# A change to a kernel

A Trainium2 kernel in Tile for eight cores. Each change is traced through the code before it is run; then its result is given, and at the end why.

## The inputs

From the reference program:

~~~python
kernel_name = 'mk_decoder_postln_d1_seqx_r2_e2dfc6'
~~~

The reference program's inputs, by name, type and shape, before any split over the cores:

~~~text
x: bfloat16 [2, 2048, 512]
ctx_1024: bfloat16 [2, 77, 512]
mask_Bx1x1xS2_ff0: bfloat16 [2, 1, 1, 77]
L0_attn_Wqkv: bfloat16 [1536, 512]
L0_attn_Wout: bfloat16 [512, 512]
L0_attn_bout: bfloat16 [512]
L0_xattn_Wq: bfloat16 [512, 512]
L0_xattn_bq: bfloat16 [512]
L0_xattn_Wk: bfloat16 [512, 512]
L0_xattn_bk: bfloat16 [512]
L0_xattn_Wv: bfloat16 [512, 512]
L0_xattn_bv: bfloat16 [512]
L0_xattn_Wo: bfloat16 [512, 512]
L0_xattn_bo: bfloat16 [512]
L0_ffn_w1: bfloat16 [8, 512, 256]
L0_ffn_b1: bfloat16 [8, 256]
L0_ffn_w2: bfloat16 [8, 256, 512]
L0_ffn_b2: bfloat16 [8, 512]
L0_ffn_centroids: bfloat16 [8, 512]
L0_ffn_w_route: bfloat16 [8, 512]
~~~

## The kernel

This version passes the check below.

~~~python
import concourse.bass as bass
from concourse import mybir
FP = mybir.dt.float32
BF = mybir.dt.bfloat16
AF = mybir.ActivationFunctionType
ALU = mybir.AluOpType
AX = mybir.AxisListType
GROUPS = [list(range(8))]
SCALE = 32.0 ** -0.5
EPS = 1e-5
NR = 4
def input_shard_spec():
    return {
        "x": ("hbm", None, None),
        "ctx_1024": ("hbm", None, None),
        "mask_Bx1x1xS2_ff0": ("hbm", None, None, None),
    }
def kernel(tc, ins, outs):
    nc = tc.nc
    out = outs[0]
    x = ins["x"]
    hg = nc.sync.partition_id() // 2
    bat_pe = nc.tensor.partition_id() % 2
    with (
        tc.tile_pool(name="w", bufs=1) as wp,
        tc.tile_pool(name="ld", bufs=2) as ld,
        tc.tile_pool(name="pt", bufs=5) as ptp,
        tc.tile_pool(name="wk", bufs=2) as wk,
        tc.tile_pool(name="dr", bufs=1, space=bass.MemoryType.DRAM) as dr,
        tc.tile_pool(name="sps", bufs=2, space=bass.MemoryType.PSUM) as sps,
        tc.tile_pool(name="ops", bufs=1, space=bass.MemoryType.PSUM) as ops,
        tc.tile_pool(name="qps", bufs=1, space=bass.MemoryType.PSUM) as qps,
        tc.tile_pool(name="mps", bufs=2, space=bass.MemoryType.PSUM) as mps,
    ):
        def misc(shape, dt=FP):
            return mps.tile(shape, dt, name="m", tag="m")
        def qbank(shape, dt=FP):
            return qps.tile(shape, dt, name="q", tag="q")
        xin = [ld.tile([128, 4, 512], BF, name="xin") for r in range(NR)]
        xr = x.rearrange("o (r i p) d -> p (o r) i d", p=128, i=4)
        nc.scalar.dma_start(out=xin[0][:], in_=xr[:, 0, :, :])
        wqkv = wp.tile([128, 3, 512], BF, name="wqkv")
        wr_ = ins["L0_attn_Wqkv"].rearrange("(s c) d -> c s d", s=3)
        nc.sync.dma_start(out=wqkv[:], in_=wr_[bass.ds(hg * 128, 128), :, :])
        nc.sync.dma_start(out=xin[1][:], in_=xr[:, 1, :, :])
        wout = wp.tile([128, 4, 512], BF, name="wout")
        nc.sync.dma_start(out=wout[:], in_=ins["L0_attn_Wout"].rearrange("(k p) n -> p k n", p=128))
        ctx = wp.tile([128, 512], BF, name="ctx")
        nc.sync.dma_start(out=ctx[:77], in_=ins["ctx_1024"].rearrange("b k d -> (b k) d"))
        mrow = wp.tile([1, 77], BF, name="mrow")
        nc.sync.dma_start(out=mrow[:], in_=ins["mask_Bx1x1xS2_ff0"].rearrange("b o u k -> (b o u) k"))
        brow = wp.tile([24, 128], BF, name="brow")
        nc.sync.dma_start(out=brow[0:4], in_=ins["L0_xattn_bq"].rearrange("(g p) -> g p", p=128))
        nc.sync.dma_start(out=brow[4:8], in_=ins["L0_xattn_bk"].rearrange("(g p) -> g p", p=128))
        nc.sync.dma_start(out=brow[8:24], in_=ins["L0_ffn_b1"].rearrange("e (f p) -> (e f) p", p=128))
        for r in range(2, NR):
            nc.sync.dma_start(out=xin[r][:], in_=xr[:, r, :, :])
        wmat = {}
        for n in ("Wk", "Wv", "Wq", "Wo"):
            wmat[n] = wp.tile([128, 4, 512], BF, name="x" + n)
            nc.sync.dma_start(out=wmat[n][:], in_=ins["L0_xattn_" + n].rearrange("(k p) n -> p k n", p=128))
        bcr = wp.tile([128, 3, 512], BF, name="bcr")
        for i, n in enumerate(("L0_attn_bout", "L0_xattn_bv", "L0_xattn_bo")):
            nc.sync.dma_start(out=bcr[:, i, :], in_=ins[n].rearrange("(o d) -> o d", o=1).to_broadcast([128, 512]))
        xres = wp.tile([128, NR, 512], BF, name="xres")
        xsrc = x.rearrange("b (r j t) d -> t (b r) j d", r=NR, j=4)
        nc.sync.dma_start(out=xres[:], in_=xsrc[:, :, bass.ds(hg, 1), :])
        b2 = wp.tile([8, 512], BF, name="b2")
        nc.sync.dma_start(out=b2[:], in_=ins["L0_ffn_b2"][:, :])
        cr = wp.tile([8, 2, 512], BF, name="cr")
        nc.sync.dma_start(out=cr[:, 0, :], in_=ins["L0_ffn_centroids"][:, :])
        nc.sync.dma_start(out=cr[:, 1, :], in_=ins["L0_ffn_w_route"][:, :])
        w1 = wp.tile([128, 8, 4, 256], BF, name="w1")
        w2 = wp.tile([128, 8, 2, 512], BF, name="w2")
        for e in range(0, 8, 2):
            nc.sync.dma_start(out=w1[:, e:e + 2], in_=ins["L0_ffn_w1"][e:e + 2].rearrange("e (k p) h -> p e k h", p=128))
        for e in range(0, 8, 4):
            nc.sync.dma_start(out=w2[:, e:e + 4], in_=ins["L0_ffn_w2"][e:e + 4].rearrange("e (k p) d -> p e k d", p=128))
        ident = wp.tile([128, 128], BF, name="ident")
        tri = wp.tile([128, 128], BF, name="tri")
        mhalf = wp.tile([128, 1], FP, name="mhalf")
        nc.vector.memset(ident[:], 1.0)
        nc.vector.memset(tri[:], 1.0)
        nc.gpsimd.affine_select(ident[:], ident[:], pattern=[[1, 128]], compare_op=ALU.is_equal, fill=0.0, base=0, channel_multiplier=-1)
        nc.gpsimd.affine_select(tri[:], tri[:], pattern=[[1, 128]], compare_op=ALU.is_ge, fill=0.0, base=0, channel_multiplier=-1)
        qblk = [wp.tile([128, 4, 4, 128], BF, name=f"qblk{i}") for i in range(2)]
        nc.vector.memset(qblk[0][:], 0.0)
        nc.gpsimd.memset(mhalf[:], -0.5)
        nc.gpsimd.memset(qblk[1][:], 0.0)
        def transpose_to(dst, srcs, bank, eng=None):
            p, m = srcs[0].shape[0], srcs[0].shape[-1]
            ps = bank([128, len(srcs), 128], BF)
            for i, s in enumerate(srcs):
                nc.tensor.transpose(ps[:m, i, :p], s, ident[:p, :p])
            (eng or nc.vector.tensor_copy)(dst, ps[:m, :, :p])
        wT = wp.tile([128, 3, 4, 128], BF, name="wT")
        kT, vN = [], []
        def qkv(r):
            bank = misc if r == 0 else qbank
            xT = ld.tile([128, 4, 512], BF, name="xT")
            for i in range(4):
                transpose_to(xT[:, :, 128 * i:128 * i + 128], [xin[r][:, i, 128 * k:128 * k + 128] for k in range(4)],
                             (misc, qbank)[i % 2] if r == 0 else qbank, nc.scalar.copy if r == 0 and i % 2 else None)
            if r == 0:
                for s in range(3):
                    transpose_to(wT[:, s], [wqkv[:, s, 128 * k:128 * k + 128] for k in range(4)],
                                 (misc, qbank)[s % 2], nc.scalar.copy if s % 2 else None)
            ps = bank([128, 512])
            for k in range(4):
                nc.tensor.matmul(ps[:], wT[:, 1, k, :], xT[:, k, :], start=k == 0, stop=k == 3)
            t = wp.tile([128, 512], BF, name=f"k_{r}")
            nc.vector.tensor_copy(t[:], ps[:])
            kT.append(t)
            ps = (misc if r == 0 else qbank)([128, 512])
            for k in range(4):
                nc.tensor.matmul(ps[:], wT[:, 0, k, :], xT[:, k, :], start=k == 0, stop=k == 3)
            if r == 0:
                src = ps
            else:
                src = ld.tile([128, 512], BF, name="qtmp", bufs=1)
                nc.vector.tensor_copy(src[:], ps[:])
            for h in range(4):
                cp = nc.scalar.copy if r == 0 and h % 2 else nc.vector.tensor_copy
                cp(qblk[r % 2][32 * h:32 * h + 32, :, h, :], src[32 * h:32 * h + 32].rearrange("p (t q) -> p t q", t=4))
            ps = qbank([128, 4, 128])
            for i in range(4):
                for k in range(4):
                    nc.tensor.matmul(ps[:, i, :], xT[:, k, 128 * i:128 * i + 128], wT[:, 2, k, :], start=k == 0, stop=k == 3)
            t = wp.tile([128, 4, 4, 33], BF, name=f"v_{r}")
            nc.gpsimd.memset(t[:, :, :, 32:33], 1.0)
            nc.vector.tensor_copy(t[:, :, :, 0:32], ps[:].rearrange("p i (h d) -> p i h d", h=4))
            vN.append(t)
        aT = [wp.tile([128, 4, 2, 128], BF, name=f"aT{r}") for r in range(NR)]
        recv = [wp.tile([128, 8, 128], BF, name=f"recv{r}") for r in range(NR)]
        fin = [wp.tile([128, 512], BF, name=f"fin{r}") for r in range(NR)]
        every = [dr.tile([8, 128, 512], BF, name=f"every{r}") for r in range(NR)]
        def attn_round(r):
            units = []
            for qb in (2 * r, 2 * r + 1):
                blk = [(2 * qb + 1, 1), (2 * qb, 1), (2 * qb, 0)] + [(kt, t) for kt in range(2 * qb) for t in range(2)]
                units += [(qb, kt, t, n == 0, n == len(blk) - 1) for n, (kt, t) in enumerate(blk)]
            O = None
            for n in range(0, len(units), 2):
                S = sps.tile([128, 2, 4, 128], FP, name="S", tag="S")
                Pt = ptp.tile([128, 2, 4, 128], BF, name="P")
                for u, (qb, kt, t, first, last) in enumerate(units[n:n + 2]):
                    nc.tensor.matmul(S[:, u].rearrange("p h q -> p (h q)"), kT[kt // 4][:, 128 * (kt % 4):128 * (kt % 4) + 128],
                                     qblk[r % 2][:, 2 * (qb % 2) + t].rearrange("p h q -> p (h q)"), start=True, stop=True)
                nc.scalar.activation(Pt[:], S[:], AF.Exp, scale=SCALE)
                for u, (qb, kt, t, first, last) in enumerate(units[n:n + 2]):
                    if kt == 2 * qb + t:
                        nc.gpsimd.tensor_tensor(Pt[:, u], Pt[:, u], tri[:, None, :].to_broadcast([128, 4, 128]), ALU.mult)
                for u, (qb, kt, t, first, last) in enumerate(units[n:n + 2]):
                    if first:
                        O = ops.tile([128, 2, 4, 33], FP, name="O")
                    for h in range(4):
                        nc.tensor.matmul(O[:, t, h, :], Pt[:, u, h, :], vN[kt // 4][:, kt % 4, h, :],
                                         start=first and h == 0, stop=last, skip_group_check=True)
                    if last:
                        rc = wk.tile([128, 2, 4], FP, name="rc")
                        nc.vector.reciprocal(rc[:], O[:, :, :, 32])
                        an = wk.tile([128, 2, 4, 32], BF, name="an")
                        nc.vector.tensor_tensor(an[:], O[:, :, :, 0:32], rc[:, :, :, None].to_broadcast([128, 2, 4, 32]), ALU.mult)
                        ps = qbank([128, 2, 128], BF)
                        for w in range(2):
                            nc.tensor.transpose(ps[:, w, :], an[:, w].rearrange("p h d -> p (h d)"), ident[:])
                        j0 = 2 * (qb % 2)
                        nc.vector.tensor_copy(aT[r][:, j0:j0 + 2], ps[:, :, None, :].to_broadcast([128, 2, 2, 128]))
        kxb = wp.tile([128, 4, 4, 77], BF, name="kxb")
        vx = wp.tile([128, 16, 33], BF, name="vx")
        mb = wp.tile([128, 1], FP, name="mb")
        bcol = wp.tile([128, 24], FP, name="bcol")
        woutT = wp.tile([128, 4, 512], BF, name="woutT")
        wrT = wp.tile([128, 4, 16], BF, name="wrT")
        identf = wp.tile([1, 1], FP, name="identf")
        def prep():
            nc.gpsimd.memset(kxb[:], 0.0)
            nc.gpsimd.memset(identf[:], 1.0)
            for k in range(4):
                transpose_to(woutT[:, k, :].rearrange("p (a b) -> p a b", a=4), [wout[:, o, 128 * k:128 * k + 128] for o in range(4)], misc)
            ps = misc([128, 24], BF)
            nc.tensor.transpose(ps[:], brow[:], ident[:24, :24])
            nc.vector.tensor_copy(bcol[:], ps[:])
            ctxT = wk.tile([128, 4, 77], BF, name="ctxT", bufs=1)
            transpose_to(ctxT[:], [ctx[:77, 128 * k:128 * k + 128] for k in range(4)], misc)
            ps = misc([128, 4, 77])
            for g in range(4):
                for k in range(4):
                    nc.tensor.matmul(ps[:, g, :], wmat["Wk"][:, k, 128 * g:128 * g + 128], ctxT[:, k], start=k == 0, stop=k == 3)
            for q in range(4):
                rows = slice(32 * q, 32 * q + 32)
                nc.vector.tensor_tensor(kxb[rows, :, q, :], ps[rows], bcol[rows, 4:8, None].to_broadcast([32, 4, 77]), ALU.add)
            ps = misc([128, 512])
            for k in range(4):
                nc.tensor.matmul(ps[:77], ctxT[:, k, :], wmat["Wv"][:, k, :], start=k == 0, stop=k == 3)
            nc.gpsimd.memset(vx[:, :, 32:33], 1.0)
            nc.vector.tensor_tensor(vx[:77, :, 0:32], ps[:77].rearrange("p (h d) -> p h d", h=16),
                                    bcr[:77, 1].rearrange("p (h d) -> p h d", h=16), ALU.add)
            ms = wk.tile([1, 77], FP, name="ms")
            mm = wk.tile([1, 1], FP, name="mm")
            nc.vector.tensor_scalar(ms[:], mrow[:], -1e9, None, ALU.mult)
            nc.vector.tensor_reduce(mm[:], ms[:], AX.X, ALU.max)
            ms2 = wk.tile([1, 77], FP, name="ms2")
            nc.vector.tensor_scalar(ms2[:], ms[:], mm[:], None, ALU.subtract)
            ps = misc([128, 1])
            nc.tensor.transpose(ps[:77, :], ms2[:], identf[:1, :1])
            nc.vector.tensor_copy(mb[:77], ps[:77])
            crn = wk.tile([8, 2, 512], BF, name="crn", bufs=1)
            sq = wk.tile([8, 512], FP, name="sq", bufs=1)
            ss = wk.tile([8, 1], FP, name="ss")
            nc.vector.tensor_tensor(sq[:], cr[:, 0, :], cr[:, 0, :], ALU.mult)
            nc.vector.tensor_reduce(ss[:], sq[:], AX.X, ALU.add)
            nc.vector.tensor_scalar(ss[:], ss[:], 1e-24, None, ALU.max)
            ci = wk.tile([8, 1], FP, name="ci")
            nc.gpsimd.tensor_tensor(ci[:], ss[:], mhalf[:8], ALU.pow)
            nc.vector.tensor_scalar(crn[:, 0, :], cr[:, 0, :], ci[:], None, ALU.mult)
            nc.vector.tensor_copy(crn[:, 1, :], cr[:, 1, :])
            ps = misc([128, 4, 2, 8], BF)
            for k in range(4):
                for u in range(2):
                    nc.tensor.transpose(ps[:, k, u, :], crn[:, u, 128 * k:128 * k + 128], ident[:8, :8])
            nc.vector.tensor_copy(wrT[:], ps[:].rearrange("p k u e -> p k (u e)"))
        def layernorm(y, st, *dsts):
            bs = wk.tile([128, 6], FP, name="bs")
            nc.vector.bn_stats(bs[:], y)
            nc.vector.bn_aggr(st[:, 0:2], bs[:])
            ve = wk.tile([128, 1], FP, name="ve")
            nc.vector.tensor_scalar(ve[:], st[:, 1:2], EPS, None, ALU.add)
            nc.gpsimd.tensor_tensor(st[:, 2:3], ve[:], mhalf[:], ALU.pow)
            for dst in dsts:
                nc.vector.tensor_scalar(dst, y, st[:, 0:1], st[:, 2:3], ALU.subtract, ALU.mult)
        def post_a(r):
            R = recv[r][:].rearrange("p (g b) t -> p g b t", b=2)
            xrb = wk.tile([128, 512], FP, name="xrb")
            nc.gpsimd.tensor_tensor(xrb[:], xres[:, r], bcr[:, 0], ALU.add)
            ps = misc([128, 512])
            for g in range(4):
                nc.tensor.matmul(ps[:], R[:, g, bass.ds(bat_pe, 1), :].rearrange("p o t -> p (o t)"), woutT[:, g, :], start=g == 0, stop=g == 3)
            y = wk.tile([128, 512], FP, name="y")
            nc.vector.tensor_tensor(y[:], ps[:], xrb[:], ALU.add)
            x1 = wk.tile([128, 512], BF, name="x1")
            x1b = y
            st = wk.tile([128, 4], FP, name="st")
            layernorm(y[:], st, x1[:], x1b[:])
            x1T = wk.tile([128, 4, 128], BF, name="x1T")
            transpose_to(x1T[:], [x1[:, 128 * k:128 * k + 128] for k in range(4)], misc)
            nc.gpsimd.tensor_tensor(x1b[:], x1b[:], bcr[:, 2], ALU.add)
            ps = misc([128, 4, 128])
            for g in range(4):
                for k in range(4):
                    nc.tensor.matmul(ps[:, g, :], wmat["Wq"][:, k, 128 * g:128 * g + 128], x1T[:, k, :], start=k == 0, stop=k == 3)
            qx = wk.tile([128, 4, 128], BF, name="qx")
            nc.vector.tensor_tensor(qx[:], ps[:], bcol[:, 0:4, None].to_broadcast([128, 4, 128]), ALU.add)
            ax = wk.tile([128, 4, 4, 32], BF, name="ax")
            Px = wk.tile([128, 4, 4, 128], BF, name="Px")
            for g in range(4):
                S = misc([128, 4, 128])
                for q in range(4):
                    nc.tensor.matmul(S[:77, q, :], kxb[:, g, q, :], qx[:, g, :], start=True, stop=True)
                nc.scalar.activation(Px[:77, g], S[:77], AF.Exp, bias=mb[:77, 0:1], scale=SCALE)
            for gp in range(2):
                O = misc([128, 2, 4, 33])
                for gg in range(2):
                    for q in range(4):
                        g = 2 * gp + gg
                        nc.tensor.matmul(O[:, gg, q, :], Px[:77, g, q, :], vx[:77, 4 * g + q, :], start=True, stop=True)
                rx = wk.tile([128, 2, 4], FP, name="rx")
                nc.vector.reciprocal(rx[:], O[:, :, :, 32])
                nc.vector.tensor_tensor(ax[:, 2 * gp:2 * gp + 2], O[:, :, :, 0:32], rx[:, :, :, None].to_broadcast([128, 2, 4, 32]), ALU.mult)
            axT = wk.tile([128, 4, 128], BF, name="axT")
            transpose_to(axT[:], [ax[:, g].rearrange("p q d -> p (q d)") for g in range(4)], misc)
            ps = misc([128, 512])
            for g in range(4):
                nc.tensor.matmul(ps[:], axT[:, g, :], wmat["Wo"][:, g, :], start=g == 0, stop=g == 3)
            y = wk.tile([128, 512], FP, name="y2", bufs=NR)
            nc.vector.tensor_tensor(y[:], ps[:], x1b[:], ALU.add)
            x2 = wk.tile([128, 512], BF, name="x2")
            x2f = y
            st = wk.tile([128, 4], FP, name="st")
            layernorm(y[:], st, x2[:], x2f[:])
            x2T = wk.tile([128, 4, 128], BF, name="x2T", bufs=NR)
            transpose_to(x2T[:], [x2[:, 128 * k:128 * k + 128] for k in range(4)], misc)
            x2l = wk.tile([128, 512], BF, name="x2l", bufs=1)
            nc.gpsimd.tensor_tensor(x2l[:], x2f[:], x2[:], ALU.subtract)
            x2lT = wk.tile([128, 4, 128], BF, name="x2lT", bufs=1)
            transpose_to(x2lT[:], [x2l[:, 128 * k:128 * k + 128] for k in range(4)], misc)
            ps = misc([128, 16])
            for n, t in enumerate((x2T, x2lT)):
                for k in range(4):
                    nc.tensor.matmul(ps[:], t[:, k, :], wrT[:, k, :], start=n + k == 0, stop=n + k == 4)
            rt = wk.tile([128, 16], FP, name="rt")
            nc.vector.tensor_copy(rt[:], ps[:])
            n2 = wk.tile([128, 2], FP, name="n2")
            nc.vector.tensor_scalar(n2[:, 0:1], st[:, 1:2], st[:, 2:3], st[:, 2:3], ALU.mult, ALU.mult)
            nc.vector.tensor_scalar(n2[:, 0:1], n2[:, 0:1], 512.0, 1e-24, ALU.mult, ALU.max)
            nc.gpsimd.tensor_tensor(n2[:, 1:2], n2[:, 0:1], mhalf[:], ALU.pow)
            lg = wk.tile([128, 8], FP, name="lg")
            nc.vector.scalar_tensor_tensor(lg[:], rt[:, 0:8], n2[:, 1:2], rt[:, 8:16], ALU.mult, ALU.add)
            mx = wk.tile([128, 8], FP, name="mx")
            nc.vector.max(mx[:], lg[:])
            nm = wk.tile([128, 1], FP, name="nm")
            nc.vector.tensor_scalar(nm[:], mx[:, 0:1], -1.0, None, ALU.mult)
            ex = wk.tile([128, 8], FP, name="ex")
            nc.scalar.activation(ex[:], lg[:], AF.Exp, bias=nm[:])
            gt = wk.tile([128, 8], FP, name="gt")
            gs = wk.tile([128, 2], FP, name="gs")
            nc.vector.scalar_tensor_tensor(gt[:], lg[:], mx[:, 1:2], ex[:], ALU.is_ge, ALU.mult, accum_out=gs[:, 0:1])
            nc.vector.reciprocal(gs[:, 1:2], gs[:, 0:1])
            gb = wk.tile([128, 8], BF, name="gb")
            nc.vector.tensor_scalar(gb[:], gt[:], gs[:, 1:2], None, ALU.mult)
            ps = misc([8, 128], BF)
            nc.tensor.transpose(ps[:], gb[:], ident[:])
            gT = wk.tile([8, 128], BF, name="gT", bufs=NR)
            nc.vector.tensor_copy(gT[:], ps[:])
            G = wk.tile([128, 8, 128], BF, name="G", bufs=NR)
            for i in range(2):
                ps = misc([128, 4, 128])
                for e in range(4):
                    nc.tensor.matmul(ps[:, e, :], gb[:, 4 * i + e:4 * i + e + 1].to_broadcast([128, 128]), ident[:], start=True, stop=True)
                nc.vector.tensor_copy(G[:, 4 * i:4 * i + 4, :], ps[:])
            return x2f, x2T, gT, G
        def moe(r, x2f, x2T, gT, G):
            hs = []
            for i in range(2):
                ps = sps.tile([128, 8, 128], FP, name="S", tag="S")
                h = wk.tile([128, 8, 128], BF, name=f"h{i}")
                for t in range(8):
                    e, hf = 4 * i + t // 2, t % 2
                    for k in range(4):
                        nc.tensor.matmul(ps[:, t, :], w1[:, e, k, 128 * hf:128 * hf + 128], x2T[:, k, :], start=k == 0, stop=k == 3)
                for t in range(8):
                    nc.scalar.activation(h[:, t], ps[:, t], AF.Gelu, bias=bcol[:, 8 + 8 * i + t:9 + 8 * i + t])
                    if t % 4 == 3:
                        sl = h[:, t - 3:t + 1, :].rearrange("p (e f) t -> p e f t", f=2)
                        e = 4 * i + t // 4 * 2
                        nc.vector.tensor_tensor(sl, sl, G[:, e:e + 2, None, :].to_broadcast([128, 2, 2, 128]), ALU.mult)
                hs.append(h)
            ps = misc([128, 512])
            nc.tensor.matmul(ps[:], gT[:], b2[:], start=True, stop=False)
            for i in range(2):
                for t in range(8):
                    e, hf = 4 * i + t // 2, t % 2
                    nc.tensor.matmul(ps[:], hs[i][:, t, :], w2[:, e, hf, :], start=False, stop=(i == 1 and t == 7))
            y = wk.tile([128, 512], FP, name="y")
            nc.vector.tensor_tensor(y[:], ps[:], x2f[:], ALU.add)
            st = wk.tile([128, 4], FP, name="st")
            layernorm(y[:], st, fin[r][:])
        with tc.collective(replica_groups=GROUPS, shared_outs=[t[:] for t in recv + every], sems=2 * NR) as cc:
            def exchange(r):
                inc = cc.remote_dma_broadcast_einops(recv[r][:], aT[r][:].rearrange("p j b t -> p (j b) t"),
                                                     remote_sem=cc.sems[r], rearrange="R p S t -> S p R t")
                cc.wait_inc(cc.sems[r], inc, acquire=[recv[r][:]])
            def gather(r):
                inc = cc.remote_dma_broadcast_einops(every[r][:], fin[r][:], remote_sem=cc.sems[NR + r], repeat="R p f -> S R p f")
                cc.wait_inc(cc.sems[NR + r], inc, acquire=[every[r][:]])
                for b in range(2):
                    dst = out[b, 512 * r:512 * r + 512, :].rearrange("(c t) d -> c t d", c=4)
                    src = every[r][:].rearrange("(j b) t d -> j b t d", b=2)
                    nc.sync.dma_start(out=dst, in_=src[:, b])
            for r in range(NR):
                qkv(r)
                attn_round(r)
                exchange(r)
            prep()
            mids = [post_a(r) for r in range(NR)]
            for r in range(NR):
                moe(r, *mids[r])
                gather(r)
~~~

## The check

Each version is built for the chip and then run in the instruction-level simulator with its race detector on. The run must end, and the outputs must be finite and agree with the reference within bounds. A version can fail by a data race, a semaphore race, a deadlock, NaN or inf, wrong values, a read of memory that it has not written, or a refusal by the build. The simulator fills memory that was never written with NaN and refuses most reads of bytes that still belong to an earlier tile. Tile gives a tile its slot at its first write; tiles of one tag take their slots in the order in which the code first writes them, while other ready work may be reordered; a deadlock over slots is found when the kernel is built.

## Change 1, to the kernel above

~~~diff
--- before.py
+++ after.py
@@ -1,3 +1,4 @@
+import math
 import concourse.bass as bass
 from concourse import mybir
 FP = mybir.dt.float32
@@ -15,6 +16,36 @@
         "ctx_1024": ("hbm", None, None),
         "mask_Bx1x1xS2_ff0": ("hbm", None, None, None),
     }
+class Plan:
+    def __init__(self):
+        self.t = 0.0
+        self.act_t = 0.0
+        self.table = "exp"
+        self.s_free = [0.0, 0.0]
+        self.m_free = [0.0, 0.0]
+    def act(self, ready, dur, table=None):
+        if table and table != self.table:
+            self.act_t += 1283
+            self.table = table
+        self.act_t = max(self.act_t, ready) + dur
+        return self.act_t
+    def run(self, gens):
+        live = [[prio, g, next(g)] for prio, g in gens]
+        while live:
+            best = None
+            for item in live:
+                ready = item[2][0]() if callable(item[2][0]) else item[2][0]
+                if ready is None:
+                    continue
+                key = (max(ready, self.t), item[0])
+                if best is None or key < best[0]:
+                    best = (key, item)
+            (at, _), item = best
+            self.t = at + item[2][1]
+            try:
+                item[2] = item[1].send(self.t)
+            except StopIteration:
+                live.remove(item)
 def kernel(tc, ins, outs):
     nc = tc.nc
     out = outs[0]
@@ -86,6 +117,8 @@
         qblk = [wp.tile([128, 4, 4, 128], BF, name=f"qblk{i}") for i in range(2)]
         nc.vector.memset(qblk[0][:], 0.0)
         nc.gpsimd.memset(mhalf[:], -0.5)
+        euler = wp.tile([128, 1], FP, name="euler")
+        nc.gpsimd.memset(euler[:], math.e)
         nc.gpsimd.memset(qblk[1][:], 0.0)
         def transpose_to(dst, srcs, bank, eng=None):
             p, m = srcs[0].shape[0], srcs[0].shape[-1]
@@ -95,41 +128,60 @@
             (eng or nc.vector.tensor_copy)(dst, ps[:m, :, :p])
         wT = wp.tile([128, 3, 4, 128], BF, name="wT")
         kT, vN = [], []
+        plan = Plan()
+        known = {}
+        def m_slot():
+            return plan.m_free[0]
+        def m_done(t):
+            plan.m_free.pop(0)
+            plan.m_free.append(t)
         def qkv(r):
-            bank = misc if r == 0 else qbank
+            first = r == 0
             xT = ld.tile([128, 4, 512], BF, name="xT")
+            t = 0.0
             for i in range(4):
+                t = yield (t if not first else 0, 264)
                 transpose_to(xT[:, :, 128 * i:128 * i + 128], [xin[r][:, i, 128 * k:128 * k + 128] for k in range(4)],
-                             (misc, qbank)[i % 2] if r == 0 else qbank, nc.scalar.copy if r == 0 and i % 2 else None)
-            if r == 0:
+                             (misc, qbank)[i % 2] if first else qbank, nc.scalar.copy if first and i % 2 else None)
+                t += 700
+            if first:
                 for s in range(3):
+                    yield (0, 264)
                     transpose_to(wT[:, s], [wqkv[:, s, 128 * k:128 * k + 128] for k in range(4)],
                                  (misc, qbank)[s % 2], nc.scalar.copy if s % 2 else None)
-            ps = bank([128, 512])
+            t = yield (t, 1052)
+            ps = (misc if first else qbank)([128, 512])
             for k in range(4):
                 nc.tensor.matmul(ps[:], wT[:, 1, k, :], xT[:, k, :], start=k == 0, stop=k == 3)
-            t = wp.tile([128, 512], BF, name=f"k_{r}")
-            nc.vector.tensor_copy(t[:], ps[:])
-            kT.append(t)
-            ps = (misc if r == 0 else qbank)([128, 512])
+            kt = wp.tile([128, 512], BF, name=f"k_{r}")
+            nc.vector.tensor_copy(kt[:], ps[:])
+            kT.append(kt)
+            t = yield (t if first else t + 900, 1052)
+            ps = (misc if first else qbank)([128, 512])
             for k in range(4):
                 nc.tensor.matmul(ps[:], wT[:, 0, k, :], xT[:, k, :], start=k == 0, stop=k == 3)
-            if r == 0:
+            if first:
                 src = ps
             else:
                 src = ld.tile([128, 512], BF, name="qtmp", bufs=1)
                 nc.vector.tensor_copy(src[:], ps[:])
             for h in range(4):
-                cp = nc.scalar.copy if r == 0 and h % 2 else nc.vector.tensor_copy
+                cp = nc.scalar.copy if first and h % 2 else nc.vector.tensor_copy
                 cp(qblk[r % 2][32 * h:32 * h + 32, :, h, :], src[32 * h:32 * h + 32].rearrange("p (t q) -> p t q", t=4))
+            known["qk", r] = t + 2000
+            t = yield (t if first else t + 900, 1056)
             ps = qbank([128, 4, 128])
             for i in range(4):
                 for k in range(4):
                     nc.tensor.matmul(ps[:, i, :], xT[:, k, 128 * i:128 * i + 128], wT[:, 2, k, :], start=k == 0, stop=k == 3)
-            t = wp.tile([128, 4, 4, 33], BF, name=f"v_{r}")
-            nc.gpsimd.memset(t[:, :, :, 32:33], 1.0)
-            nc.vector.tensor_copy(t[:, :, :, 0:32], ps[:].rearrange("p i (h d) -> p i h d", h=4))
-            vN.append(t)
+            v = wp.tile([128, 4, 4, 33], BF, name=f"v_{r}")
+            nc.gpsimd.memset(v[:, :, :, 32:33], 1.0)
+            known["last"] = nc.vector.tensor_copy(v[:, :, :, 0:32], ps[:].rearrange("p i (h d) -> p i h d", h=4))
+            vN.append(v)
+            known["v", r] = t + 1200
+        def qkv_all(rounds):
+            for r in rounds:
+                yield from qkv(r)
         aT = [wp.tile([128, 4, 2, 128], BF, name=f"aT{r}") for r in range(NR)]
         recv = [wp.tile([128, 8, 128], BF, name=f"recv{r}") for r in range(NR)]
         fin = [wp.tile([128, 512], BF, name=f"fin{r}") for r in range(NR)]
@@ -139,20 +191,29 @@
             for qb in (2 * r, 2 * r + 1):
                 blk = [(2 * qb + 1, 1), (2 * qb, 1), (2 * qb, 0)] + [(kt, t) for kt in range(2 * qb) for t in range(2)]
                 units += [(qb, kt, t, n == 0, n == len(blk) - 1) for n, (kt, t) in enumerate(blk)]
-            O = None
-            for n in range(0, len(units), 2):
+            state = {"o_free": 0.0}
+            def scores(n, end):
                 S = sps.tile([128, 2, 4, 128], FP, name="S", tag="S")
                 Pt = ptp.tile([128, 2, 4, 128], BF, name="P")
                 for u, (qb, kt, t, first, last) in enumerate(units[n:n + 2]):
                     nc.tensor.matmul(S[:, u].rearrange("p h q -> p (h q)"), kT[kt // 4][:, 128 * (kt % 4):128 * (kt % 4) + 128],
                                      qblk[r % 2][:, 2 * (qb % 2) + t].rearrange("p h q -> p (h q)"), start=True, stop=True)
                 nc.scalar.activation(Pt[:], S[:], AF.Exp, scale=SCALE)
+                done = plan.act(end + 150, 910, "exp")
+                plan.s_free.pop(0)
+                plan.s_free.append(done + 60)
+                ready = done + 100
                 for u, (qb, kt, t, first, last) in enumerate(units[n:n + 2]):
                     if kt == 2 * qb + t:
-                        nc.gpsimd.tensor_tensor(Pt[:, u], Pt[:, u], tri[:, None, :].to_broadcast([128, 4, 128]), ALU.mult)
+                        nc.vector.tensor_tensor(Pt[:, u], Pt[:, u], tri[:, None, :].to_broadcast([128, 4, 128]), ALU.mult)
+                        ready += 500
+                return Pt, ready
+            def values(n, Pt, ready):
                 for u, (qb, kt, t, first, last) in enumerate(units[n:n + 2]):
                     if first:
-                        O = ops.tile([128, 2, 4, 33], FP, name="O")
+                        state["O"] = ops.tile([128, 2, 4, 33], FP, name="O", tag="O")
+                    O = state["O"]
+                    end = yield (max(ready, known["v", r], state["o_free"] if first else 0), 100)
                     for h in range(4):
                         nc.tensor.matmul(O[:, t, h, :], Pt[:, u, h, :], vN[kt // 4][:, kt % 4, h, :],
                                          start=first and h == 0, stop=last, skip_group_check=True)
@@ -161,11 +222,37 @@
                         nc.vector.reciprocal(rc[:], O[:, :, :, 32])
                         an = wk.tile([128, 2, 4, 32], BF, name="an")
                         nc.vector.tensor_tensor(an[:], O[:, :, :, 0:32], rc[:, :, :, None].to_broadcast([128, 2, 4, 32]), ALU.mult)
-                        ps = qbank([128, 2, 128], BF)
-                        for w in range(2):
-                            nc.tensor.transpose(ps[:, w, :], an[:, w].rearrange("p h d -> p (h d)"), ident[:])
-                        j0 = 2 * (qb % 2)
-                        nc.vector.tensor_copy(aT[r][:, j0:j0 + 2], ps[:, :, None, :].to_broadcast([128, 2, 2, 128]))
+                        state["o_free"] = end + 900
+                        state["out"] = (qb, an, end + 1000)
+            def output(qb, an, ready):
+                end = yield (lambda: max(ready, m_slot()), 132)
+                ps = misc([128, 2, 128], BF)
+                for w in range(2):
+                    nc.tensor.transpose(ps[:, w, :], an[:, w].rearrange("p h d -> p (h d)"), ident[:])
+                j0 = 2 * (qb % 2)
+                nc.vector.tensor_copy(aT[r][:, j0:j0 + 2], ps[:, :, None, :].to_broadcast([128, 2, 2, 128]))
+                m_done(end + 700)
+                known["aT", r] = end + 700
+            pend = []
+            wait = 0
+            for n in range(0, len(units), 2):
+                end = yield (lambda: max(known["qk", r], plan.s_free[0]) if ("qk", r) in known else None, 526)
+                pend.append((n, *scores(n, end)))
+                if len(pend) > 2:
+                    yield from values(*pend.pop(0))
+                if "out" in state:
+                    wait += 1
+                    if wait > 1:
+                        yield from output(*state.pop("out"))
+                        wait = 0
+            for p in pend:
+                yield from values(*p)
+            yield from output(*state.pop("out"))
+        def attn_all():
+            for r in range(NR):
+                yield from attn_round(r)
+                exchange(r)
+                known["recv", r] = known["aT", r] + 3000
         kxb = wp.tile([128, 4, 4, 77], BF, name="kxb")
         vx = wp.tile([128, 16, 33], BF, name="vx")
         mb = wp.tile([128, 1], FP, name="mb")
@@ -176,13 +263,31 @@
         def prep():
             nc.gpsimd.memset(kxb[:], 0.0)
             nc.gpsimd.memset(identf[:], 1.0)
+            nc.gpsimd.memset(vx[:, :, 32:33], 1.0)
+            def late():
+                return known.get(("v", 0))
             for k in range(4):
+                t = yield (lambda: late() and max(late(), m_slot()), 264)
                 transpose_to(woutT[:, k, :].rearrange("p (a b) -> p a b", a=4), [wout[:, o, 128 * k:128 * k + 128] for o in range(4)], misc)
+                m_done(t + 700)
+            t = yield (lambda: max(12000, m_slot()), 300)
+            with tc.issue_after(known["last"].ins):
+                ms = wk.tile([1, 77], FP, name="ms")
+                mm = wk.tile([1, 1], FP, name="mm")
+                nc.vector.tensor_scalar(ms[:], mrow[:], -1e9, None, ALU.mult)
+                nc.vector.tensor_reduce(mm[:], ms[:], AX.X, ALU.max)
+                ms2 = wk.tile([1, 77], FP, name="ms2")
+                nc.vector.tensor_scalar(ms2[:], ms[:], mm[:], None, ALU.subtract)
             ps = misc([128, 24], BF)
             nc.tensor.transpose(ps[:], brow[:], ident[:24, :24])
             nc.vector.tensor_copy(bcol[:], ps[:])
+            m_done(t + 600)
+            t = yield (lambda: max(15000, m_slot()), 160)
             ctxT = wk.tile([128, 4, 77], BF, name="ctxT", bufs=1)
             transpose_to(ctxT[:], [ctx[:77, 128 * k:128 * k + 128] for k in range(4)], misc)
+            m_done(t + 700)
+            tc_ = t + 800
+            t = yield (lambda: max(tc_, m_slot()), 640)
             ps = misc([128, 4, 77])
             for g in range(4):
                 for k in range(4):
@@ -190,36 +295,38 @@
             for q in range(4):
                 rows = slice(32 * q, 32 * q + 32)
                 nc.vector.tensor_tensor(kxb[rows, :, q, :], ps[rows], bcol[rows, 4:8, None].to_broadcast([32, 4, 77]), ALU.add)
+            m_done(t + 2200)
+            t = yield (lambda: max(tc_, m_slot()), 1052)
             ps = misc([128, 512])
             for k in range(4):
                 nc.tensor.matmul(ps[:77], ctxT[:, k, :], wmat["Wv"][:, k, :], start=k == 0, stop=k == 3)
-            nc.gpsimd.memset(vx[:, :, 32:33], 1.0)
             nc.vector.tensor_tensor(vx[:77, :, 0:32], ps[:77].rearrange("p (h d) -> p h d", h=16),
                                     bcr[:77, 1].rearrange("p (h d) -> p h d", h=16), ALU.add)
-            ms = wk.tile([1, 77], FP, name="ms")
-            mm = wk.tile([1, 1], FP, name="mm")
-            nc.vector.tensor_scalar(ms[:], mrow[:], -1e9, None, ALU.mult)
-            nc.vector.tensor_reduce(mm[:], ms[:], AX.X, ALU.max)
-            ms2 = wk.tile([1, 77], FP, name="ms2")
-            nc.vector.tensor_scalar(ms2[:], ms[:], mm[:], None, ALU.subtract)
+            m_done(t + 1200)
+            t = yield (m_slot, 200)
             ps = misc([128, 1])
             nc.tensor.transpose(ps[:77, :], ms2[:], identf[:1, :1])
             nc.vector.tensor_copy(mb[:77], ps[:77])
+            m_done(t + 500)
             crn = wk.tile([8, 2, 512], BF, name="crn", bufs=1)
             sq = wk.tile([8, 512], FP, name="sq", bufs=1)
             ss = wk.tile([8, 1], FP, name="ss")
-            nc.vector.tensor_tensor(sq[:], cr[:, 0, :], cr[:, 0, :], ALU.mult)
-            nc.vector.tensor_reduce(ss[:], sq[:], AX.X, ALU.add)
-            nc.vector.tensor_scalar(ss[:], ss[:], 1e-24, None, ALU.max)
             ci = wk.tile([8, 1], FP, name="ci")
-            nc.gpsimd.tensor_tensor(ci[:], ss[:], mhalf[:8], ALU.pow)
-            nc.vector.tensor_scalar(crn[:, 0, :], cr[:, 0, :], ci[:], None, ALU.mult)
-            nc.vector.tensor_copy(crn[:, 1, :], cr[:, 1, :])
+            with tc.issue_after(known["last"].ins):
+                nc.vector.tensor_tensor(sq[:], cr[:, 0, :], cr[:, 0, :], ALU.mult)
+                nc.vector.tensor_reduce(ss[:], sq[:], AX.X, ALU.add)
+                nc.vector.tensor_scalar(ss[:], ss[:], 1e-24, None, ALU.max)
+                nc.gpsimd.tensor_tensor(ci[:], ss[:], mhalf[:8], ALU.pow)
+                nc.vector.tensor_scalar(crn[:, 0, :], cr[:, 0, :], ci[:], None, ALU.mult)
+                nc.vector.tensor_copy(crn[:, 1, :], cr[:, 1, :])
+            tc2 = t + 4000
+            t = yield (lambda: max(tc2, m_slot()), 300)
             ps = misc([128, 4, 2, 8], BF)
             for k in range(4):
                 for u in range(2):
                     nc.tensor.transpose(ps[:, k, u, :], crn[:, u, 128 * k:128 * k + 128], ident[:8, :8])
             nc.vector.tensor_copy(wrT[:], ps[:].rearrange("p k u e -> p k (u e)"))
+            m_done(t + 500)
         def layernorm(y, st, *dsts):
             bs = wk.tile([128, 6], FP, name="bs")
             nc.vector.bn_stats(bs[:], y)
@@ -230,9 +337,12 @@
             for dst in dsts:
                 nc.vector.tensor_scalar(dst, y, st[:, 0:1], st[:, 2:3], ALU.subtract, ALU.mult)
         def post_a(r):
+            def at(t):
+                return lambda: max(t, m_slot())
             R = recv[r][:].rearrange("p (g b) t -> p g b t", b=2)
             xrb = wk.tile([128, 512], FP, name="xrb")
             nc.gpsimd.tensor_tensor(xrb[:], xres[:, r], bcr[:, 0], ALU.add)
+            t = yield (lambda: max(known["recv", r], m_slot()) if ("recv", r) in known else None, 1052)
             ps = misc([128, 512])
             for g in range(4):
                 nc.tensor.matmul(ps[:], R[:, g, bass.ds(bat_pe, 1), :].rearrange("p o t -> p (o t)"), woutT[:, g, :], start=g == 0, stop=g == 3)
@@ -242,23 +352,34 @@
             x1b = y
             st = wk.tile([128, 4], FP, name="st")
             layernorm(y[:], st, x1[:], x1b[:])
+            m_done(t + 900)
+            t = yield (at(t + 3300), 264)
             x1T = wk.tile([128, 4, 128], BF, name="x1T")
             transpose_to(x1T[:], [x1[:, 128 * k:128 * k + 128] for k in range(4)], misc)
             nc.gpsimd.tensor_tensor(x1b[:], x1b[:], bcr[:, 2], ALU.add)
+            m_done(t + 600)
+            t = yield (at(t + 680), 1056)
             ps = misc([128, 4, 128])
             for g in range(4):
                 for k in range(4):
                     nc.tensor.matmul(ps[:, g, :], wmat["Wq"][:, k, 128 * g:128 * g + 128], x1T[:, k, :], start=k == 0, stop=k == 3)
             qx = wk.tile([128, 4, 128], BF, name="qx")
             nc.vector.tensor_tensor(qx[:], ps[:], bcol[:, 0:4, None].to_broadcast([128, 4, 128]), ALU.add)
+            m_done(t + 900)
+            tq = t + 950
+            px = []
             ax = wk.tile([128, 4, 4, 32], BF, name="ax")
             Px = wk.tile([128, 4, 4, 128], BF, name="Px")
             for g in range(4):
+                t = yield (at(tq), 264)
                 S = misc([128, 4, 128])
                 for q in range(4):
                     nc.tensor.matmul(S[:77, q, :], kxb[:, g, q, :], qx[:, g, :], start=True, stop=True)
                 nc.scalar.activation(Px[:77, g], S[:77], AF.Exp, bias=mb[:77, 0:1], scale=SCALE)
+                px.append(plan.act(t + 200, 580, "exp"))
+                m_done(px[-1] + 60)
             for gp in range(2):
+                t = yield (at(px[2 * gp + 1] + 100), 200)
                 O = misc([128, 2, 4, 33])
                 for gg in range(2):
                     for q in range(4):
@@ -267,8 +388,12 @@
                 rx = wk.tile([128, 2, 4], FP, name="rx")
                 nc.vector.reciprocal(rx[:], O[:, :, :, 32])
                 nc.vector.tensor_tensor(ax[:, 2 * gp:2 * gp + 2], O[:, :, :, 0:32], rx[:, :, :, None].to_broadcast([128, 2, 4, 32]), ALU.mult)
+                m_done(t + 900)
+            t = yield (at(t + 1000), 264)
             axT = wk.tile([128, 4, 128], BF, name="axT")
             transpose_to(axT[:], [ax[:, g].rearrange("p q d -> p (q d)") for g in range(4)], misc)
+            m_done(t + 600)
+            t = yield (at(t + 700), 1052)
             ps = misc([128, 512])
             for g in range(4):
                 nc.tensor.matmul(ps[:], axT[:, g, :], wmat["Wo"][:, g, :], start=g == 0, stop=g == 3)
@@ -278,18 +403,27 @@
             x2f = y
             st = wk.tile([128, 4], FP, name="st")
             layernorm(y[:], st, x2[:], x2f[:])
+            m_done(t + 900)
+            t = yield (at(t + 3400), 264)
             x2T = wk.tile([128, 4, 128], BF, name="x2T", bufs=NR)
             transpose_to(x2T[:], [x2[:, 128 * k:128 * k + 128] for k in range(4)], misc)
+            m_done(t + 600)
+            known["x2T", r] = t + 700
+            known["x2Tt", r] = x2T
             x2l = wk.tile([128, 512], BF, name="x2l", bufs=1)
             nc.gpsimd.tensor_tensor(x2l[:], x2f[:], x2[:], ALU.subtract)
+            t = yield (at(t + 1600), 264)
             x2lT = wk.tile([128, 4, 128], BF, name="x2lT", bufs=1)
             transpose_to(x2lT[:], [x2l[:, 128 * k:128 * k + 128] for k in range(4)], misc)
+            m_done(t + 600)
+            t = yield (at(t + 700), 220)
             ps = misc([128, 16])
-            for n, t in enumerate((x2T, x2lT)):
+            for n, src in enumerate((x2T, x2lT)):
                 for k in range(4):
-                    nc.tensor.matmul(ps[:], t[:, k, :], wrT[:, k, :], start=n + k == 0, stop=n + k == 4)
+                    nc.tensor.matmul(ps[:], src[:, k, :], wrT[:, k, :], start=n + k == 0, stop=n + k == 4)
             rt = wk.tile([128, 16], FP, name="rt")
             nc.vector.tensor_copy(rt[:], ps[:])
+            m_done(t + 300)
             n2 = wk.tile([128, 2], FP, name="n2")
             nc.vector.tensor_scalar(n2[:, 0:1], st[:, 1:2], st[:, 2:3], st[:, 2:3], ALU.mult, ALU.mult)
             nc.vector.tensor_scalar(n2[:, 0:1], n2[:, 0:1], 512.0, 1e-24, ALU.mult, ALU.max)
@@ -298,53 +432,89 @@
             nc.vector.scalar_tensor_tensor(lg[:], rt[:, 0:8], n2[:, 1:2], rt[:, 8:16], ALU.mult, ALU.add)
             mx = wk.tile([128, 8], FP, name="mx")
             nc.vector.max(mx[:], lg[:])
-            nm = wk.tile([128, 1], FP, name="nm")
-            nc.vector.tensor_scalar(nm[:], mx[:, 0:1], -1.0, None, ALU.mult)
+            df = wk.tile([128, 8], FP, name="df")
+            nc.vector.tensor_scalar(df[:], lg[:], mx[:, 0:1], None, ALU.subtract)
             ex = wk.tile([128, 8], FP, name="ex")
-            nc.scalar.activation(ex[:], lg[:], AF.Exp, bias=nm[:])
+            if r == NR - 1:
+                nc.gpsimd.tensor_tensor(ex[:], euler[:].to_broadcast([128, 8]), df[:], ALU.pow)
+                t += 1700
+            else:
+                t = yield (t + 1100, 0)
+                nc.scalar.activation(ex[:], df[:], AF.Exp)
+                plan.act(t, 200, "exp")
             gt = wk.tile([128, 8], FP, name="gt")
             gs = wk.tile([128, 2], FP, name="gs")
             nc.vector.scalar_tensor_tensor(gt[:], lg[:], mx[:, 1:2], ex[:], ALU.is_ge, ALU.mult, accum_out=gs[:, 0:1])
             nc.vector.reciprocal(gs[:, 1:2], gs[:, 0:1])
             gb = wk.tile([128, 8], BF, name="gb")
             nc.vector.tensor_scalar(gb[:], gt[:], gs[:, 1:2], None, ALU.mult)
+            t = yield (at(t + 1700), 100)
             ps = misc([8, 128], BF)
             nc.tensor.transpose(ps[:], gb[:], ident[:])
             gT = wk.tile([8, 128], BF, name="gT", bufs=NR)
             nc.vector.tensor_copy(gT[:], ps[:])
+            m_done(t + 400)
+            tg = t
             G = wk.tile([128, 8, 128], BF, name="G", bufs=NR)
             for i in range(2):
+                t = yield (at(tg), 264)
                 ps = misc([128, 4, 128])
                 for e in range(4):
                     nc.tensor.matmul(ps[:, e, :], gb[:, 4 * i + e:4 * i + e + 1].to_broadcast([128, 128]), ident[:], start=True, stop=True)
                 nc.vector.tensor_copy(G[:, 4 * i:4 * i + 4, :], ps[:])
-            return x2f, x2T, gT, G
-        def moe(r, x2f, x2T, gT, G):
-            hs = []
+                m_done(t + 900)
+            known["G", r] = t + 900
+            mids[r] = (x2f, x2T, gT, G)
+        def moe(r):
+            yield (lambda: known.get(("G", r)) if r < NR - 1 else known.get(("x2T", r)), 0)
+            hs, hd = [], []
+            x2T = known["x2Tt", r]
             for i in range(2):
+                t = yield (lambda: plan.s_free[0], 32 * 66)
                 ps = sps.tile([128, 8, 128], FP, name="S", tag="S")
                 h = wk.tile([128, 8, 128], BF, name=f"h{i}")
-                for t in range(8):
-                    e, hf = 4 * i + t // 2, t % 2
+                for u in range(8):
+                    e, hf = 4 * i + u // 2, u % 2
                     for k in range(4):
-                        nc.tensor.matmul(ps[:, t, :], w1[:, e, k, 128 * hf:128 * hf + 128], x2T[:, k, :], start=k == 0, stop=k == 3)
-                for t in range(8):
-                    nc.scalar.activation(h[:, t], ps[:, t], AF.Gelu, bias=bcol[:, 8 + 8 * i + t:9 + 8 * i + t])
-                    if t % 4 == 3:
-                        sl = h[:, t - 3:t + 1, :].rearrange("p (e f) t -> p e f t", f=2)
-                        e = 4 * i + t // 4 * 2
-                        nc.vector.tensor_tensor(sl, sl, G[:, e:e + 2, None, :].to_broadcast([128, 2, 2, 128]), ALU.mult)
+                        nc.tensor.matmul(ps[:, u, :], w1[:, e, k, 128 * hf:128 * hf + 128], x2T[:, k, :], start=k == 0, stop=k == 3)
+                for u in range(8):
+                    nc.scalar.activation(h[:, u], ps[:, u], AF.Gelu, bias=bcol[:, 8 + 8 * i + u:9 + 8 * i + u])
+                plan.act(t - 1600, 0, "gelu")
+                done = plan.act(t - 1600, 2010, "gelu")
+                plan.s_free.pop(0)
+                plan.s_free.append(done + 60)
                 hs.append(h)
-            ps = misc([128, 512])
+                hd.append(done + 500)
+            yield (lambda: known.get(("G", r)), 0)
+            x2f, _, gT, G = mids[r]
+            for i in range(2):
+                for u in range(0, 8, 4):
+                    sl = hs[i][:, u:u + 4, :].rearrange("p (e f) t -> p e f t", f=2)
+                    e = 4 * i + u // 2
+                    nc.vector.tensor_tensor(sl, sl, G[:, e:e + 2, None, :].to_broadcast([128, 2, 2, 128]), ALU.mult)
+            t = yield (max(hd[0], known["G", r] + 300, known.get("q_free", 0)), 263)
+            ps = qbank([128, 512])
             nc.tensor.matmul(ps[:], gT[:], b2[:], start=True, stop=False)
             for i in range(2):
-                for t in range(8):
-                    e, hf = 4 * i + t // 2, t % 2
-                    nc.tensor.matmul(ps[:], hs[i][:, t, :], w2[:, e, hf, :], start=False, stop=(i == 1 and t == 7))
+                for u in range(0, 8, 2):
+                    t = yield (hd[i], 526)
+                    for v in (u, u + 1):
+                        e, hf = 4 * i + v // 2, v % 2
+                        nc.tensor.matmul(ps[:], hs[i][:, v, :], w2[:, e, hf, :], start=False, stop=(i == 1 and v == 7))
+            known["q_free"] = t + 800
             y = wk.tile([128, 512], FP, name="y")
             nc.vector.tensor_tensor(y[:], ps[:], x2f[:], ALU.add)
             st = wk.tile([128, 4], FP, name="st")
             layernorm(y[:], st, fin[r][:])
+            gather(r)
+        def moe_all():
+            yield (lambda: known.get(("aT", NR - 1)), 0)
+            for r in range(NR):
+                yield from moe(r)
+        def post_all():
+            for r in range(NR):
+                yield from post_a(r)
+        mids = {}
         with tc.collective(replica_groups=GROUPS, shared_outs=[t[:] for t in recv + every], sems=2 * NR) as cc:
             def exchange(r):
                 inc = cc.remote_dma_broadcast_einops(recv[r][:], aT[r][:].rearrange("p j b t -> p (j b) t"),
@@ -357,12 +527,5 @@
                     dst = out[b, 512 * r:512 * r + 512, :].rearrange("(c t) d -> c t d", c=4)
                     src = every[r][:].rearrange("(j b) t d -> j b t d", b=2)
                     nc.sync.dma_start(out=dst, in_=src[:, b])
-            for r in range(NR):
-                qkv(r)
-                attn_round(r)
-                exchange(r)
-            prep()
-            mids = [post_a(r) for r in range(NR)]
-            for r in range(NR):
-                moe(r, *mids[r])
-                gather(r)
+            with tc.manual_schedule(engines={mybir.EngineType.PE, mybir.EngineType.Activation}):
+                plan.run([(0, attn_all()), (1, post_all()), (2, qkv_all(range(NR))), (3, prep()), (4, moe_all())])
~~~

### Trace

1. The diff, in its order.
 - `Plan`: a Python model with PE clock `t`, `act_t`, `s_free`, `m_free`. It picks the generator with the smallest `(max(ready, t), prio)`, so its choices fix the order in which the code is written.
 - `euler`: [128,1] FP constant written by GpSimd.
 - `qkv`: a generator; same tiles `xT`, `k_r`, `v_r`, `qblk[r % 2]`, tags `m`, `q`.
 - `attn_round`: scores, values and output split; mask product on VectorE; output bank from `qbank` to `misc`.
 - `prep`: a generator; `vx` ones column earlier; mask row and centroid arithmetic inside `issue_after`.
 - `post_a`: a generator; `nm` replaced by `df`; last round uses GpSimd `pow`.
 - `moe`: a generator; gate product after both Gelu halves; `ps` from `misc` to `qbank`.
 - The tail: `manual_schedule` for PE and Activation, five generators with priorities attention 0, post 1, qkv 2, prep 3, moe 4.

2. New operands. `euler` is written before `plan.run` starts and broadcast like `gb`; `pow` on GpSimd has SBUF operands only. The mask product reads `Pt` and `tri` in SBUF. Since exp(lg − max) equals e to `df`, the values match. Closed by `nc.gpsimd.memset(euler[:], math.e)`.

3. Banks held across yields. `O` stays open across yields, but its tag has one user chain. The `moe` accumulation in `qbank` also spans yields; its other user is `qkv`, and `moe_all` waits on `known.get(("aT", NR - 1))`, set only after round 3 values were emitted, which read `known["v", 3]`. Closed.

4. Does any generator read a tile that another has not yet written in code order? The old code ran all of `prep()` before any `post_a`. Now `post_a` waits only for `known["recv", r]` and `m_slot()`; no yield of it names `kxb`, `mb`, `vx` or `wrT`. Only plan time separates them, and prep has lower priority. The plan must be run by hand.

5. Start. `qkv(0)`: seven transposes to 1848, K to 2900, Q to 3952 (qk0 = 5952), V to 5008 (v0 = 6208). `qkv(1)` T1 ends 5272. Attention n=0 at 5952–6478, n=2 to 7004; `qkv(1)` T2 to 7268; prep transposes to 7532 and 7796; n=4 to 8322, values to 8522; n=6 to 9048; T3 to 9312; prep to 9576; unit 2 to 9676; prep (fourth) to 9940; T4 to 10276; unit 3 at 10576–10676; n=8 to 11202; values to 11402; output to 11534; values to 11734. K1 to 12786, last values to 12986. Prep `bcol` step to 13286. Q1 at 13686–14738 (qk1 = 16738). Output to 14870, so recv0 = 15570 + 3000 = 18570. Prep `ctxT` at 15000–15160, `tc_` = 15960. V1 at 15638–16694.

6. `qblk` reuse: does `qkv(2)` overwrite `qblk[0]` before round 0 scores are emitted? The last round 0 scores are at 11202, while `qkv(2)` starts at 16694. Closed for that pair.

7. Round 1. T1 of `qkv(2)` to 16958; n=0 to 17484; n=2 to 18010 with `s_free` = [18604, 19514]. T2 to 18274. Prep's `kxb` step at 18274–18914; `m_free` becomes [15860, 21114]. Prep's next yield is the Wv step, ready at 15960 already, but priority 3.
 - 18914: attention n=4, values, n=6, values until 20366; next score waits for 20560.
 - 20366: post 0 (ready 18570, priority 1) beats prep; to 21418, next at 24718.
 - Attention n=8, n=10 and values until 22870; next 23064.
 - 22870: T3 (ready 18974, priority 2) beats prep; to 23134.
 - n=12 and values until 23860; next 23974.
 - 23860: T4 (ready 23834) beats prep; to 24124.
 - n=14 to 24650, unit 10 to 24750; unit 11 waits for 25650.
 - 24750: post `x1T` (ready 24718) to 25014.
 - 25014: K2 (ready 24824, priority 2) beats prep; to 26066.
 - Attention unit 11, n=16, values, output, n=18, values until 27750; next 27812.
 - 27750: post Wq step (ready 25694) to 28806; `tq` = 29756, `m_free` = [27724, 29706].
 - n=20, values, n=22, values until 30258; next 30452.
 - 30258: post's first `S` step, ready max(29756, 27724), priority 1, is chosen over Q2 (ready 26966) and prep.

8. The margin at 23860 is only 26 units. If T4 had lost, prep would have emitted Wv alone; `mb` is written one prep step later still, after `t = yield (m_slot, 200)`, and needs a further gap. The arithmetic is deterministic, with build-time constants, so the order above is the one written.

9. What does the step at 30258 read? It emits `nc.scalar.activation(Px[:77, g], S[:77], AF.Exp, bias=mb[:77, 0:1], scale=SCALE)`. The sole writer of `mb` is `nc.vector.tensor_copy(mb[:77], ps[:77])` in prep, two yields after `kxb` and not yet emitted. `kxb` (18914), `bcol` (13286) and `woutT` (9940) are written; `mb` is not. Dependencies are tracked from accesses traced so far, so there is no earlier write to wait for, and a tile gets a slot only at its first write. ScalarE reads the bias as a [128,1] pointer operand, as the Trainium skill's ScalarE page describes, so the bytes are really consumed. This is a read of memory never written.

10. Remaining places. `vx[:77, :, 0:32]` is written in the same starved Wv step and read by the later `O` matmuls, exposed in the same way; its ones column alone is early. `wrT` comes later still in prep and also has no guard. For round 2, Q2 gets in at 31712–32764 and V2 at 33696–34752, ahead of qk2 plus three scores, so `known["v", 2]` exists. `qblk[1]` is rewritten by `qkv(3)` after round 1's last scores at 31048. Closed.

11. Weighing: the `mb` read before any write follows on every schedule, because the order is fixed in Python; `vx` follows behind it. NaN would be the consequence if the read went through, and a slot wait is a lesser alternative if the read of a slotless tile blocks. The forecast is a failure by a read of unwritten memory.

Verdict before the run: it reads memory that it has not written, or goes out of bounds (chance of passing: 7 in 100).

### Result

The version read memory that it had not written, or went out of bounds.

~~~text
concourse.bass_interp.WorkerFailure: Worker process crashed during simulation: 1 (exit code 1), 2 (exit code 1), 3 (exit code 1), 4 (exit code 1), 5 (exit code 1), 6 (exit code 1), 7 (exit code 1), 8 (exit code 1)
Worker 1 raised RuntimeError: Attempt to read data for sbuf tensor mb_204 (id: 46) accessed memory that's uninitialized
(The other workers' errors are in this exception's `raised`, and on stderr.)
~~~

## Trying a fix

Step 9 found this: `mb_204` is `mb`, read as the `Exp` bias by the step chosen at 30258 before prep wrote it. Steps 4 and 10 name `vx` and `wrT` as equally unguarded. This repair ties those yields, and that of `known["v", r]`, to the writers being emitted.

~~~diff
--- before.py
+++ after.py
@@ -214,5 +214,5 @@
                         state["O"] = ops.tile([128, 2, 4, 33], FP, name="O", tag="O")
                     O = state["O"]
-                    end = yield (max(ready, known["v", r], state["o_free"] if first else 0), 100)
+                    end = yield (lambda: max(ready, known["v", r], state["o_free"] if first else 0) if ("v", r) in known else None, 100)
                     for h in range(4):
                         nc.tensor.matmul(O[:, t, h, :], Pt[:, u, h, :], vN[kt // 4][:, kt % 4, h, :],
@@ -308,4 +308,5 @@
             nc.tensor.transpose(ps[:77, :], ms2[:], identf[:1, :1])
             nc.vector.tensor_copy(mb[:77], ps[:77])
+            known["mb"] = t + 500
             m_done(t + 500)
             crn = wk.tile([8, 2, 512], BF, name="crn", bufs=1)
@@ -327,4 +328,5 @@
                     nc.tensor.transpose(ps[:, k, u, :], crn[:, u, 128 * k:128 * k + 128], ident[:8, :8])
             nc.vector.tensor_copy(wrT[:], ps[:].rearrange("p k u e -> p k (u e)"))
+            known["wrT"] = t + 500
             m_done(t + 500)
         def layernorm(y, st, *dsts):
@@ -372,5 +374,5 @@
             Px = wk.tile([128, 4, 4, 128], BF, name="Px")
             for g in range(4):
-                t = yield (at(tq), 264)
+                t = yield (lambda: max(tq, known["mb"], m_slot()) if "mb" in known else None, 264)
                 S = misc([128, 4, 128])
                 for q in range(4):
@@ -417,5 +419,5 @@
             transpose_to(x2lT[:], [x2l[:, 128 * k:128 * k + 128] for k in range(4)], misc)
             m_done(t + 600)
-            t = yield (at(t + 700), 220)
+            t = yield (lambda: max(t + 700, known["wrT"], m_slot()) if "wrT" in known else None, 220)
             ps = misc([128, 16])
             for n, src in enumerate((x2T, x2lT)):
~~~

`post_a` now cannot emit a `mb` or `vx` reader before prep has written both, because prep emits `vx` before `mb`; the router matmuls wait for `wrT` likewise. Prep waits for no post step, so the gates open. The new order after 30258 is the risk: `qblk` reuse keeps a wide margin, and a missing `known["v", r]` now waits. A slot deadlock or a race that the first fault hid remains possible. Chance of passing: 76 in 100.

The patched version passed the check.

The run confirms that the patched version passes the check; it was not run on a chip. The patch cures the fault: the flags for `mb` and `wrT` are set after the writers, and the `mb` flag covers `vx`. Round 0's first cross-attention step gives up its early place. No run tested the `wrT` and `known["v", r]` hunks alone. The reads of `woutT` and `bcol` in `post_a`, and the reuse of `qblk`, still rest on estimated times.

## Why change 1 failed

Tile derives a dependency from accesses already traced, so a read emitted before its writer has no write to wait for. Before the change, `prep()` ran whole before the list of `post_a(r)` calls, and that code order protected the reads. In the change the order comes from `Plan.run`.

A chip would be harmed too: by the code, no semaphore would order the bias read after the copy, so Exp would take whatever bytes lay there.

The trace in hindsight. The forecast was right. Step 9 decided it, with the missing guard from step 4 and the order from step 7. Step 9 rested on how the builder treats a read without an earlier traced write; the message settles it for `mb`. Steps 4 and 10 also named `vx` and `wrT`; no message names them, and the patched version orders `vx` through the `mb` flag and `wrT` through its own.

To carry over. When straight-line kernel code becomes generators resumed by a planner, check for each tile shared between generators that the reader's yield, or an earlier yield of the same generator, tests a flag set after the writer's code, or that something else in the code fixes that order, since estimated times and priorities do not by themselves guarantee that the write is traced first.
